# A change to a kernel

A Trainium2 kernel in raw Bass for eight cores. Each change is traced through the code before it is run; then its result is given, and at the end why.

## The inputs

The reference program's inputs, by name, type and shape, before any split over the cores:

~~~text
L0_attn_x: float32 [16, 1024, 256]
L0_attn_W_ret: float32 [256, 256]
L0_attn_b_ret: float32 [256]
L0_attn_ln1_scale: float32 [256]
L0_attn_ln1_bias: float32 [256]
L0_attn_W1: float32 [256, 1024]
L0_attn_b1: float32 [1024]
L0_attn_W2: float32 [1024, 256]
L0_attn_b2: float32 [256]
L0_attn_ln2_scale: float32 [256]
L0_attn_ln2_bias: float32 [256]
L0_ffn_W_fc: float32 [1024, 256]
L0_ffn_ln_w: float32 [1024]
L0_ffn_ln_b: float32 [1024]
L0_ffn_W_proj: float32 [256, 1024]
~~~

## The kernel

This version passes the check below. Parts that the changes do not touch are left out, as marked.

~~~python
from contextlib import ExitStack
import concourse.bass as bass
from concourse import mybir
F32 = mybir.dt.float32
F16 = mybir.dt.float16
U32 = mybir.dt.uint32
ALU = mybir.AluOpType
ACT = mybir.ActivationFunctionType
AX_X = mybir.AxisListType.X
P = 128
H = 256
F = 1024
KC = H // P
FC = F // P
# ... lines 15 to 17 left out
NG = 4
LAG, LAG2 = 3, 3
EARLY, EARLY1 = 2, 1
SQ = 5
WARM_START, WARM_X0, WARM_PARTS, WARM_RET, WARM_SUMS, WARM_XHAT = 1, 1, 1, 2, 1, 2
NORM_SCALE = 2.0 ** 10
PART_SCALE = 2.0 ** 14
GATE_SCALE = 2.0 ** 6
EPS = 1e-5
COLUMNS, _next = {}, 0
for _name, _width in (("b_ret", KC), ("s1", KC), ("bias1", KC), ("b1", FC), ("ln_w", FC), ("ln_b", FC)):
    COLUMNS[_name] = (_next, _next + _width)
    _next += _width
N_COLUMNS = _next
ROWS = ("s1", "bias1", "b2", "s2", "bias2")
S_RET, S_W1, S_W1_RAW, S_B1, S_BIAS1, S_W2, S_LNW, S_LNB = range(8)
S_GELU = S_W1_RAW
W1_FIRST = slice(0, F // 4)
W1_REST = (slice(F // 4, F // 2), slice(F // 2, F))
# ... lines 37 to 49 stand in the diff
VARIANCE_AT, CENTRE_AT, OUT_AT = 1, 2, {2: (3, 3), 3: (3,)}
OUT_FIRST_AT = (1, 2)
PARTS_AT = 6
def preln_retention_ffn_ternary_kernel(nc, x, W_ret, W1, W2, W_fcT, W_projT, columns, b_rows, out):
    B, S, _ = x.shape
    BLOCKS = B * S // TOK
    assert S == 2 * TOK and BLOCKS == 4
    LAST = BLOCKS - 1
    X1_BY_VECTOR = (0,)
    TAIL = range(1, BLOCKS)
    x_flat = x.rearrange("b s d -> (b s) d")
    out_flat = out.rearrange("b s d -> (b s) d")
    with ExitStack() as ctx:
        def sb(name, shape, dt=F32):
            return ctx.enter_context(nc.sbuf_tensor(name, shape, dt))
        def sem(name):
            return ctx.enter_context(nc.semaphore(name))
        wret_hi, wret_lo = sb("wret_hi", [P, KC, H], F16), sb("wret_lo", [P, KC, H], F16)
# ... lines 68 to 74 left out
        bret_half, b1_full, gate_col = sb("bret_half", [P, KC]), sb("b1_full", [P, FC]), sb("gate_col", [P, FC])
        rows = sb("rows", [P, len(ROWS), H])
# ... lines 77 to 79 left out
        s1_row, hbias_row, b2_row, s2_row, bias2_row = (rows[:, n] for n in range(len(ROWS)))
# ... lines 81 to 92 left out
        ret_scale, w1_scale, w2_scale, gate_back, lnb_back = (
            sb(n, [P, 1]) for n in ("ret_scale", "w1_scale", "w2_scale", "gate_back", "lnb_back"))
        lnb_scaled, rest = sb("lnb_scaled", [P, FC]), sb("rest", [P, 2 * FC])
# ... lines 96 to 121 left out
        parts = wret_raw[:].rearrange("p c n -> p (c n)").bitcast(F16).rearrange("p (c m) -> p c m", m=P)
# ... lines 123 to 141 left out
        def transposed_to(last_x2=False):
            return [bank[:].rearrange("p t d -> p (t d)") for bank in acc] if last_x2 else [bank[:] for bank in front]
        def totals_of(b, n):
            return (acc[0][:, 0] if b == LAST - 1 else front[0])[:, n * TILES:(n + 1) * TILES]
        b1_sums, w2_sums, abs_sums_all = acc[1][:, 0, 0:FC], acc[1][:, 0, FC:FC + 3], acc[0][:, 0, 0:2]
        loaded = {n: sem(f"loaded_{n}") for n in ("W_ret", "W1", "W2", "W_fc", "W_proj0", "W_proj1", "cols", "rows")}
        constants = sem("constants")
        sums_ret, sums_w1, sums_w2, sums_abs = (sem(n) for n in ("sums_ret", "sums_w1", "sums_w2", "sums_abs"))
        squares_w1 = sem("squares_w1")
        totals_ret, totals_w1, totals_w2, totals_abs = (
            sem(n) for n in ("totals_ret", "totals_w1", "totals_w2", "totals_abs"))
        dve_setup = sem("dve_setup")
        ret_scaled, w1_scaled, w2_scaled = sem("ret_scaled"), sem("w1_scaled"), sem("w2_scaled")
        b1_products, b1_ready = sem("b1_products"), sem("b1_ready")
        wret_hi_done, w1_hi_done, w2_hi_done = sem("wret_hi_done"), sem("w1_hi_done"), sem("w2_hi_done")
        wret_lo_done, w1_lo_done, w2_lo_done = sem("wret_lo_done"), sem("w1_lo_done"), sem("w2_lo_done")
        w1_product_done, w1_lo_rest = sem("w1_product_done"), sem("w1_lo_rest")
        scales_done = sem("scales_done")
# ... lines 160 to 166 stand in the diff
        x_loaded, y_stored = [sem("x_loaded0"), sem("x_loaded1")], [sem("y_stored0"), sem("y_stored1")]
        bn_done = {n: sem(f"bn_done_{n}") for n in LN}
        st_ready = {n: sem(f"st_ready_{n}") for n in LN}
        eps_added = {n: sem(f"eps_added_{n}") for n in LN + ("g",)}
        rs_done = {n: sem(f"rs_done_{n}") for n in LN + ("g",)}
        x0_ready, xbias_ready = sem("x0_ready"), sem("xbias_ready")
        x0_transposed, x0_hi, x0_lo = sem("x0_transposed"), sem("x0_hi"), sem("x0_lo")
        gates_ready, tanh_ready, scan_ready = sem("gates_ready"), sem("tanh_ready"), sem("scan_ready")
        ret_back, hs_ready = sem("ret_back"), sem("hs_ready")
        xhat_ready, hmul_done, hres_ready = sem("xhat_ready"), sem("hmul_done"), sem("hres_ready")
        xh_transposed, xh_hi, xh_lo = sem("xh_transposed"), sem("xh_hi"), sem("xh_lo")
        up1, gelu1, g1_hi, g1_lo = sem("up1"), sem("gelu1"), sem("g1_hi"), sem("g1_lo")
        down1, z_ready = sem("down1"), sem("z_ready")
        zn_done, zmul_done, z_shifted, x1_ready = (sem(n) for n in ("zn_done", "zmul_done", "z_shifted", "x1_ready"))
        x2_ready, x1b_ready, gback_ready = sem("x2_ready"), sem("x1b_ready"), sem("gback_ready")
        x2_transposed, x2_hi, x2_lo = sem("x2_transposed"), sem("x2_hi"), sem("x2_lo")
        up2, gelu2 = sem("up2"), sem("gelu2")
        g2_hi, g2_lo, squared = sem("g2_hi"), sem("g2_lo"), sem("squared")
# ... lines 185 to 194 left out
        def back_at(k):
            return BACK_SECOND_AT if k == 0 else RET_AT
# ... lines 197 to 202 left out
        def statx_at(k):
            return {0: STATX0_AT, 1: STATX1_AT}.get(k, STATX_AT)
# ... lines 205 to 212 left out
        def runs(b):
            return 0 <= b < BLOCKS
# ... lines 215 to 217 left out
        def _(sp):
# ... lines 219 to 222 left out
            def weight(dst, src, name):
                sp.dma_start(dst, src.rearrange("(c p) d -> p c d", p=P)).then_inc(loaded[name], 16)
# ... lines 225 to 231 left out
            sp.dma_start(rows[:].rearrange("p n d -> p (n d)"), b_rows.partition_broadcast(P))\
                .then_inc(loaded["rows"], 16)
            for half in range(2):
                weight(wproj_raw[:, half * FC // 2:(half + 1) * FC // 2],
                       W_projT[half * F // 2:(half + 1) * F // 2, :], f"W_proj{half}")
            for k in range(-1, BLOCKS + 2):
                if runs(k + 3) and runs(k + 1):
                    sp.wait_ge(xbias_ready, nth(k + 1, 1, 1))
                    load(k + 3)
                if runs(k - 2):
# ... lines 242 to 247 left out
            for n, s in enumerate(y_stored):
                sp.wait_ge(s, sum(16 * TILES // store_tiles(b) for b in range(n, BLOCKS, 2)))
        @block.gpsimd
        def _(pool):
# ... lines 252 to 260 left out
            def inverse_root(n, b, negated=True):
                if n == "g":
                    pool.wait_ge(g_diff, nth(b, 1, 1))
                    pool.tensor_scalar(var_eps[n][:], mean_sq[:], EPS, EPS, ALU.add, ALU.max)\
                        .then_inc(eps_added[n], 1)
                else:
                    pool.wait_ge(st_ready[n], nth(b, 1, 1))
                    last = pool.tensor_scalar(var_eps[n][:], mv[n][:, :, 1], *VARIANCE[n], ALU.mult, ALU.add)
                    if negated:
                        last = pool.tensor_scalar(neg_mean[n][:], mv[n][:, :, 0], -1.0, None, ALU.mult)
                    last.then_inc(eps_added[n], 1)
                pool.wait_ge(eps_added[n], nth(b, 1, 1))
                pool.tensor_tensor(rstd[n][:], var_eps[n][:], expo[:], ALU.pow).then_inc(rs_done[n], 1)
                pool.wait_ge(rs_done[n], nth(b, 1, 1))
            def normalise(dst, src, n, done, first=0):
                for t in range(first, TILES):
                    last = pool.tensor_scalar(dst[:, t], src[:, t], neg_mean[n][:, t:t + 1],
                                              rstd[n][:, t:t + 1], ALU.add, ALU.mult)
                last.then_inc(done, 1)
            def over_tiles(row):
                return row[:, None, :].to_broadcast([P, TILES, H])
            def w1_scaled_part(part, kc):
                pool.tensor_scalar(w1_product[:, kc, W1_REST[part]], w1_raw[:, kc, W1_REST[part]],
                                   w1_inv[:, kc:kc + 1], None, ALU.mult).then_inc(w1_product_done, 1)
            def w1_low(part):
                cut = W1_REST[part]
                pool.wait_ge(w1_product_done, KC * (part + 1))
                for kc in range(KC):
# ... lines 289 to 294 stand in the diff
                pool.tensor_scalar(w2_scale[:], pow2[:, S_W2:S_W2 + 1], pow2[:, S_GELU:S_GELU + 1],
                                   PART_SCALE ** -2, ALU.mult, ALU.mult).then_inc(scales_done, 1)
                pool.tensor_scalar(gate_back[:], pow2[:, S_LNW:S_LNW + 1], 1.0 / GATE_SCALE, None, ALU.mult)\
                    .then_inc(scales_done, 1)
                pool.tensor_scalar(lnb_back[:], pow2[:, S_LNB:S_LNB + 1], 1.0 / GATE_SCALE, None, ALU.mult)\
                    .then_inc(scales_done, 1)
                for dst, name, at in ((gate_col, "ln_w", S_LNW), (lnb_scaled, "ln_b", S_LNB)):
# ... lines 302 to 308 stand in the diff
                inverse_root("g", b)
                pool.tensor_scalar(g_back[:], rstd["g"][:], gate_back[:, 0:1], None, ALU.mult)\
                    .then_inc(gback_ready, 1)
            def add_bias(b):
                pool.tensor_tensor(x_bias[:, b % 2], x_in[:, b % 2], over_tiles(bias2_row), ALU.add)\
                    .then_inc(xbias_ready, 1)
            def add_square(b, c):
                pool.wait_ge(squared, nth(b, FC, c + 1))
                if c > 1:
                    pool.wait_ge(sq_added, sq_count(b, c - 1))
                total = g_sum[b % 2][:, 1]
                pool.tensor_tensor(total, total, square[:, square_home(b, c)], ALU.add).then_inc(sq_added, 1)
            def first_bias(b):
                pool.wait_ge(st_ready["x"], nth(b, 1, 1))
                add_bias(b)
            def residual(b):
                pool.wait_ge(xhat_ready, nth(b, 1, 1))
                pool.tensor_tensor(h_res[:, b % 2], xhat[:], over_tiles(s1_row), ALU.mult).then_inc(hmul_done, 1)
# ... lines 327 to 329 left out
            def x2_out(b):
                inverse_root("1", b)
# ... lines 332 to 337 left out
            def pick_rows():
                pool.wait_ge(b1_ready, 1)
                for pick, base, step in ((pick_cs, P // 2 - 1, -1), (pick_bp, -P // 2, 1)):
                    pool.affine_select(out=pick, in_=ones[:], compare_op=ALU.is_ge, fill=0.0,
                                       base=base, pattern=[[0, P]], channel_multiplier=step).then_inc(picks_ready, 1)
            def z_normalised(k):
                inverse_root("z", k)
                normalise(x1_of[k], z, "z", zn_done)
            def z_multiplied(k):
                pool.wait_ge(zn_done, k)
                pool.tensor_tensor(x1_of[k], x1_of[k], over_tiles(s2_row), ALU.mult).then_inc(zmul_done, 1)
            def z_to_x1(k):
                pool.wait_ge(zmul_done, k)
                pool.tensor_tensor(x1_of[k], x1_of[k], x_bias[:, k % 2], ALU.add).then_inc(x1_ready, 1)
            def hidden_normalised(b):
                inverse_root("h", b)
                normalise(xhat, hs, "h", xhat_ready)
            def next_x(b):
                inverse_root("x", b)
                normalise(x0_of[b], x_in[:, b % 2], "x", x0_ready)
            def x1_out(k):
                z_normalised(k)
                z_multiplied(k)
# ... lines 361 to 369 stand in the diff
                hidden_normalised(2)
                next_x(3)
                for c in range(1, FC):
                    add_square(0, c)
                x1_out(1)
                first_bias(2)
                residual(2)
                x2_out(1)
                first_bias(3)
                hidden_normalised(3)
                gate_roots(0)
                add_row(0)
                add_row(1)
                x1_out(2)
                residual(3)
                x2_out(2)
                add_row(2)
            def second_layers():
# ... lines 388 to 397 left out
                for c in range(1, squares_added(LAST) + 1):
                    add_square(LAST, c)
                    if c == 1:
                        gate_roots(2)
                add_row(LAST)
                gate_roots(LAST)
            inverse_root("x", 0)
            normalise(x0, x_in[:, 0], "x", x0_ready, BY_VECTOR)
            pool.wait_ge(wret_lo_done, 1)
            pool.memset(parts, 0.0).then_inc(parts_zeroed, 1)
            next_x(1)
            pool.wait_ge(w1_scaled, 2)
            pool.wait_ge(sums_w1, KC)
            for kc in range(KC):
                w1_scaled_part(0, kc)
            w1_scaled_part(1, 0)
            inverse_root("h", 0, negated=False)
            pool.wait_ge(b1_ready, 1)
# ... lines 416 to 424 stand in the diff
            second_layers()
        @block.scalar
        def _(act):
            act.dma_start(cols[:], columns).then_inc(loaded["cols"], 16)
            act.wait_ge(constants, 2)
            act.activation(warm_act[:], ones[:, 0:1], ACT.Gelu_apprx_tanh)
            def high_parts(b, dst, transposed, done, banks=transposed_to()):
                for m in range(KC):
                    act.wait_ge(transposed, nth(b, KC, m + 1))
                    act.activation(dst[:, m], banks[m], ACT.Copy).then_inc(done, 1)
            def gates_tanh(b):
                for m in range(KC):
                    act.wait_ge(gates_ready, nth(b, KC, m + 1))
                    act.activation(front[m][:], front[m][:], ACT.Tanh, bias=bret_half[:, m:m + 1],
                                   scale=ret_scale[:, 0:1]).then_inc(tanh_ready, 1)
            def abs_sums_fc():
                act.wait_ge(loaded["W_fc"], 16)
                act.activation(scratch[0], wfc_raw[:].rearrange("p c d -> p (c d)"), ACT.Abs,
                               accum_out=abs_sum[:, 0:1]).then_inc(sums_abs, 1)
            def abs_sums_proj(half):
                act.wait_ge(loaded[f"W_proj{half}"], 16)
                act.activation(scratch[1][:, half * F:(half + 1) * F],
                               wproj_raw[:, half * FC // 2:(half + 1) * FC // 2].rearrange("p c d -> p (c d)"),
                               ACT.Abs, accum_out=abs_sum[:, 1 + half:2 + half]).then_inc(sums_abs, 1)
            def below(n, half):
                if (n, half) == (0, 0):
# ... lines 451 to 453 left out
                flat = raw[:, half * chunks:(half + 1) * chunks].rearrange("p c d -> p (c d)")
                dst = scratch[n][:, half * F:(half + 1) * F]
                act.activation(dst, flat, ACT.Sign, bias=nthr[:, n:n + 1], scale=-1.0).then_inc(signs_done, 1)
                act.wait_ge(signs_done, 2 * n + half + 1)
                act.activation(dst, dst, ACT.Relu).then_inc(below_done[n], 1)
            def w2_high(half):
                cut = slice(half * FC // 2, (half + 1) * FC // 2)
                act.activation(w2_hi[:, cut], w2_raw[:, cut], ACT.Copy, scale=part_inv[:, S_W2:S_W2 + 1])\
                    .then_inc(w2_hi_done, 1)
# ... lines 463 to 475 left out
                        if c_last + 1 <= squares_added(last):
                            act.wait_ge(sq_added, sq_count(last, c_last + 1))
                        else:
                            act.wait_ge(sq_totals, nth(last, 1, 1))
                act.activation(dst, ring[c % NG][:], ACT.Square).then_inc(squared, 1)
            def start_sum(b):
                if b >= 2:
                    act.wait_ge(g_totals, nth(b - 2, 1, 1))
                act.activation(g_sum[b % 2][:, 0], ring[0][:], ACT.Copy).then_inc(g_started, 1)
            def gelu_and_high(k, c):
                g = ring[c % NG]
                act.wait_ge(up1, nth(k, FC, c + 1))
                act.activation(g[:], g[:], ACT.Gelu_apprx_tanh, bias=b1_full[:, c:c + 1],
                               scale=w1_scale[:, 0:1]).then_inc(gelu1, 1)
                act.wait_ge(gelu1, nth(k, FC, c + 1))
                act.activation(g1T_hi[:, c], g[:], ACT.Copy, scale=part_inv[:, S_GELU:S_GELU + 1])\
                    .then_inc(g1_hi, 1)
            def step(k):
# ... lines 494 to 501 stand in the diff
                        gates_tanh(k + 1)
                    if (k, c) in BELOW_AT:
                        below(*BELOW_AT[k, c])
                    if c == GATES_AT and gates_in(k):
                        gates_tanh(k + 1)
                    if c == x2t_at(k) and k in (1, 2):
                        high_parts(k - 1, x2T[(k - 1) % 2][0], x2_transposed, x2_hi)
                for c in range(FC):
                    if k == 1:
                        second(k - 1, c)
                    if c == (XHAT_AT if k == 1 else 0) and runs(k + 1):
                        high_parts(k + 1, xhT_hi, xh_transposed, xh_hi)
            def second(b, c):
                gelu_second(b, c)
                if b == 0 and c == 0:
                    act.wait_ge(scales_done, 5)
                act.wait_ge(gelu2, nth(b, FC, c + 1))
                act.activation(g2T_hi[:, c], ring[c % NG][:], ACT.Copy, scale=gate_col[:, c:c + 1])\
# ... lines 520 to 531 left out
            act.wait_ge(loaded["W_ret"], 16)
            act.activation(square[:, 0], wret_raw[:].rearrange("p c n -> p (c n)"), ACT.Square,
                           accum_out=sq_sum[:, S_RET:S_RET + 1]).then_inc(sums_ret, 1)
            act.wait_ge(ret_scaled, 1)
            act.activation(wret_hi[:], wret_raw[:], ACT.Copy, scale=part_inv[:, S_RET:S_RET + 1])\
                .then_inc(wret_hi_done, 1)
            high_parts(0, x0T_hi, x0_transposed, x0_hi)
            act.wait_ge(loaded["W1"], 16)
            for kc in range(KC):
                act.activation(w1_junk[:, kc], w1_raw[:, kc], ACT.Square, accum_out=w1_sq[:, kc:kc + 1])\
                    .then_inc(sums_w1, 1)
            act.wait_ge(ret_scaled, 2)
            gates_tanh(0)
            act.wait_ge(loaded["W2"], 16)
            act.activation(w2_junk, w2_raw.rearrange("p c n -> p (c n)"), ACT.Square,
                           accum_out=sq_sum[:, S_W2:S_W2 + 1]).then_inc(sums_w2, 1)
            high_parts(1, x0T_hi, x0_transposed, x0_hi, ring_banks(0))
            act.wait_ge(w1_scaled, 2)
            for kc in range(KC):
# ... lines 551 to 561 stand in the diff
            second_layers()
        @block.vector
        def _(dve):
            count = [0]
            def go(instruction):
                count[0] += 1
                instruction.then_inc(dve_setup, 1)
            def settle():
                dve.wait_ge(dve_setup, count[0])
            def link(instruction):
                go(instruction)
                settle()
            def small_columns():
                dve.wait_ge(loaded["cols"], 16)
                for n, name in enumerate(("b1", "bias1", "ln_w", "ln_b")):
                    go(dve.tensor_reduce(out=small[:, n:n + 1], in_=column(name), axis=AX_X, op=ALU.max,
                                         apply_absolute_value=True))
                go(dve.tensor_tensor(s1_sq[:], column("s1"), column("s1"), ALU.mult))
                link(dve.tensor_scalar(bret_half[:], column("b_ret"), 0.5, None, ALU.mult))
                go(dve.tensor_tensor(sq_sum[:, S_B1:S_BIAS1 + 1], small[:, 0:2], small[:, 0:2], ALU.mult))
# ... lines 582 to 598 left out
            def retention_low():
                dve.wait_ge(wret_hi_done, 1)
                dve.scalar_tensor_tensor(wret_lo[:], wret_raw[:], part_inv[:, S_RET:S_RET + 1], wret_hi[:],
                                         ALU.mult, ALU.subtract).then_inc(wret_lo_done, 1)
            def w1_squares():
                dve.wait_ge(sums_w1, KC)
                link(dve.tensor_tensor(w1s_sq[:], w1_sq[:], s1_sq[:], ALU.mult))
                for n, src in ((S_W1, w1s_sq), (S_W1_RAW, w1_sq)):
                    dve.tensor_reduce(out=sq_sum[:, n:n + 1], in_=src[:], axis=AX_X, op=ALU.add)\
# ... lines 608 to 617 left out
            def hidden_sums():
                go(dve.tensor_copy(sq_all[:, S_W1_RAW:S_BIAS1 + 1], ring[2][:, 1:4]))
                go(dve.tensor_copy(w1s_total[:], ring[2][:, 0:1]))
            def hidden_scales():
# ... lines 622 to 624 left out
                settle()
                go(dve.tensor_copy(sq_all[:, S_W2:S_LNB + 1], w2_sums))
# ... lines 627 to 632 left out
            def thresholds():
                dve.wait_ge(totals_abs, 1)
                dve.tensor_scalar(thr[:], abs_sums_all, 0.5 / (H * F), 0.5e-6, ALU.mult, ALU.add)\
                    .then_inc(abs_read, 1)
                dve.wait_ge(abs_read, 1)
                dve.tensor_scalar(nthr[:], thr[:], -1.0, None, ALU.mult).then_inc(nthr_ready, 1)
            def w1_low():
                for kc in range(KC):
                    dve.wait_ge(w1_hi_done, kc + 1)
                    dve.scalar_tensor_tensor(w1_lo[:, kc, W1_FIRST], w1_raw[:, kc, W1_FIRST], w1_inv[:, kc:kc + 1],
                                             w1_hi[:, kc, W1_FIRST], ALU.mult, ALU.subtract).then_inc(w1_lo_done, 1)
            def w2_low(half):
                dve.wait_ge(w2_hi_done, half + 1)
                cut = slice(half * FC // 2, (half + 1) * FC // 2)
                dve.scalar_tensor_tensor(w2_lo[:, cut], w2_raw[:, cut], part_inv[:, S_W2:S_W2 + 1], w2_hi[:, cut],
                                         ALU.mult, ALU.subtract).then_inc(w2_lo_done, 1)
            def ternary(n, half):
                raw, dst = ((wfc_raw, qfc), (wproj_raw, qproj))[n]
                cut = slice(half * raw.shape[1] // 2, (half + 1) * raw.shape[1] // 2)
                flat, flat_dst = (t[:, cut].rearrange("p c d -> p (c d)") for t in (raw, dst))
# ... lines 653 to 674 stand in the diff
            def ternary_rows():
                dve.wait_ge(part_totals, 1)
# ... lines 677 to 684 stand in the diff
                for t in range(TILES):
                    last = dve.bn_aggr(mv[n][:, t], bn[n][:, t])
                last.then_inc(st_ready[n], 1)
            def moments(n, src):
                for t in range(TILES):
                    last = dve.bn_stats(bn[n][:, t], src[:, t])
                last.then_inc(bn_done[n], 1)
            def statistics(n, b, src):
                moments(n, src)
                aggregate(n, b)
            def moments_x(b):
                dve.wait_ge(x_loaded[b % 2], loads_of(b))
                moments("x", x_in[:, b % 2])
            def aggregate_x(b):
                if b > 0:
                    dve.wait_ge(x0_ready, nth(b - 1, 1, 1))
                aggregate("x", b)
            def normalise(b, dst, src, n, done, tiles=TILES):
                dve.wait_ge(rs_done[n], nth(b, 1, 1))
                for t in range(tiles):
                    last = dve.tensor_scalar(dst[:, t], src[:, t], mv[n][:, t, 0:1],
                                             rstd[n][:, t:t + 1], ALU.subtract, ALU.mult)
                last.then_inc(done, 1)
            def low_parts(b, dst_hi, dst_lo, hi_done, lo_done, banks=transposed_to()):
                for m in range(KC):
                    dve.wait_ge(hi_done, nth(b, KC, m + 1))
                    dve.tensor_tensor(dst_lo[:, m], banks[m], dst_hi[:, m], ALU.subtract).then_inc(lo_done, 1)
# ... lines 712 to 733 left out
            def variance_g(b):
                dve.wait_ge(sq_totals, nth(b, 1, 1))
                dve.wait_ge(g_means, nth(b, 2, 2))
                dve.scalar_tensor_tensor(mean_sq[:], totals_of(b, 1), 1.0 / F, mean2[:], ALU.mult, ALU.subtract)\
# ... lines 738 to 746 left out
            def finish_out(b, j):
# ... lines 748 to 751 left out
                    dve.wait_ge(y_stored[b % 2], 2 * 16 * (b // 2))
                for t in (2 * j, 2 * j + 1):
                    src = y[:, 0, t] if b == 0 else acc_of(b)[t // 2][:, t % 2]
                    dve.scalar_tensor_tensor(y[:, b % 2, t], src, g_back[:, t:t + 1],
                                             x1_of[b][:, t], ALU.mult, ALU.add).then_inc(y_ready, 1)
            def add_gates(b, c):
                if c == 1:
                    dve.wait_ge(g_started, nth(b, 1, 1))
                else:
                    dve.wait_ge(g_added, nth(b, FC - 1, c - 1))
                dve.wait_ge(squared, nth(b, FC, c + 1))
                total = g_sum[b % 2][:, 0]
                dve.tensor_tensor(total, ring[c % NG][:], total, ALU.add).then_inc(g_added, 1)
            def low_gates(b, c):
                if c == 0:
                    dve.wait_ge(g_started, nth(b, 1, 1))
                else:
                    dve.wait_ge(squared, nth(b, FC, c + 1))
                dve.scalar_tensor_tensor(g2T_lo[:, c], ring[c % NG][:], gate_col[:, c:c + 1],
# ... lines 771 to 776 stand in the diff
                                             h_res[:, k % 2, 2 * j:2 * j + 2], ALU.mult, ALU.add)\
                        .then_inc(z_ready, 1)
            def statistics_z(k):
                dve.wait_ge(z_ready, nth(k, 2, 2))
                statistics("z", k, z)
            def statistics_1(k):
                dve.wait_ge(x1_ready, nth(k, 1, 1))
                statistics("1", k, x1_of[k])
            def first_normalised(k):
                x1_k = x1_of[k]
                dve.wait_ge(st_ready["z"], nth(k, 1, 1))
                for t in range(TILES):
                    last = dve.scalar_tensor_tensor(x1_k[:, t], z[:, t], mv["z"][:, t, 0:1], s2_row,
                                                    ALU.subtract, ALU.mult)
                last.then_inc(z_shifted, 1)
                dve.wait_ge(z_shifted, X1_BY_VECTOR.index(k) + 1)
                dve.wait_ge(rs_done["z"], nth(k, 1, 1))
                dve.wait_ge(xbias_ready, nth(k, 1, 1))
                for t in range(TILES):
# ... lines 796 to 798 left out
            def second_layers():
                for b in TAIL:
                    for c in range(FC):
# ... lines 802 to 816 left out
                        if b > 1:
                            for j, at in enumerate(OUT_AT[b]):
                                if c == at:
# ... lines 820 to 828 left out
            def step(k):
# ... lines 830 to 833 left out
                for c in range(FC):
                    if runs(k):
                        dve.wait_ge(g1_hi, nth(k, FC, c + 1))
                        dve.scalar_tensor_tensor(g1T_lo[:, c], ring[c % NG][:], part_inv[:, S_GELU:S_GELU + 1],
                                                 g1T_hi[:, c], ALU.mult, ALU.subtract).then_inc(g1_lo, 1)
                    if c == X0T_AT and gates_in(k):
                        low_parts(k + 1, x0T_hi, x0T_lo, x0_hi, x0_lo)
                    if c == GATES_AT and gates_in(k):
                        scan(k + 1)
                    if k == 1 and c == X1_FIRST_AT:
                        first_normalised(k - 1)
                    if c == stat1_at(k) and runs(k - 1):
                        statistics_1(k - 1)
                    if k == LAST:
                        for j in range(2):
                            if c == OUT_FIRST_AT[j]:
                                finish_out(0, j)
                    if k == 0 and c == SCAN_SECOND_AT:
# ... lines 852 to 858 stand in the diff
                    if c == statx_at(k) and runs(k + 2):
                        moments_x(k + 2)
                        aggregate_x(k + 2)
                if k in (0, 2):
                    low_parts(k + 1, xhT_hi, xhT_lo, xh_hi, xh_lo)
                first_out(k)
                if k == 1:
                    for c in range(FC):
                        low_gates(k - 1, c)
                        if c > 0:
                            add_gates(k - 1, c)
                        if c == STATZ_FIRST_AT:
                            statistics_z(k)
                        if c == XHAT_AT:
                            low_parts(k + 1, xhT_hi, xhT_lo, xh_hi, xh_lo)
                        if c == PARTS_AT:
                            copy_parts()
                    ternary_rows()
# ... lines 877 to 881 left out
                for t in (2 * j, 2 * j + 1):
                    last = dve.bn_stats(bn["x"][:, t], x_in[:, 0, t])
            last.then_inc(bn_done["x"], 1)
            aggregate_x(0)
            retention_scale()
            normalise(0, x0, x_in[:, 0], "x", x0_first, BY_VECTOR)
            retention_low()
            low_parts(0, x0T_hi, x0T_lo, x0_hi, x0_lo)
            moments_x(1)
            aggregate_x(1)
            w1_squares()
            scan(0)
            w1_root()
            w1_scales()
            residual_in(0)
            low_parts(1, x0T_hi, x0T_lo, x0_hi, x0_lo, ring_banks(0))
            hidden_sums()
            normalise(0, xhat, hs, "h", xhat_ready)
# ... lines 900 to 906 stand in the diff
        @block.tensor
        def _(pe):
            def keep_warm(n, bank=acc[0][:].rearrange("p t d -> p (t d)")):
                for j in range(n):
                    pe.matmul(bank, warm[:, 0:P], warm[:], start=True, stop=True)
            def transposes(src, done, banks=transposed_to(), freed=None):
                for m in range(KC):
                    if freed is not None:
                        pe.wait_ge(y_ready, nth(freed, TILES, 2 * m + 2))
                    for t in range(TILES):
                        last = pe.transpose(banks[m][:, t * P:(t + 1) * P], src[:, t, m * P:(m + 1) * P], ident[:])
                    last.then_inc(done, 1)
            def over_partitions(dst, src, done):
                pe.matmul(dst, ones[:], src, start=True, stop=True).then_inc(done, 1)
            def bias_products(c0, c1):
                for c in range(c0, c1):
                    for kc in range(KC):
                        last = pe.matmul(b1_sums[:, c:c + 1], w1_raw[:, kc, c * P:(c + 1) * P],
# ... lines 925 to 927 left out
            def products(dst, parts, first=True, last=True, **kw):
                for n, (lhsT, rhs) in enumerate(parts):
                    mm = pe.matmul(dst, lhsT, rhs, start=first and n == 0, stop=last and n == len(parts) - 1, **kw)
# ... lines 931 to 999 left out
            def totals(b, n):
# ... lines 1001 to 1008 left out
                for t in range(TILES):
                    for j, part in enumerate(parts_of):
# ... lines 1011 to 1025 left out
            def part_products():
                pe.wait_ge(xh_lo, nth(2, KC, KC))
                pe.wait_ge(parts_ready, 2)
                for c in range(FC):
                    last = pe.matmul(front[0][:, 0:H], parts[:, c], qproj[:, c], start=(c == 0), stop=(c == FC - 1))
                last.then_inc(part_sums, 1)
            def part_rows_out():
                pe.wait_ge(picks_ready, 2)
# ... lines 1034 to 1039 left out
            def step(k):
                for c in range(FC + LAG):
                    if c < FC and runs(k) and not (c < EARLY1 and starts_early(k)):
# ... lines 1043 to 1049 left out
                    if c >= LAG and runs(k):
                        if c == LAG and k == 2:
                            pe.wait_ge(centred, nth(k - 2, 1, 1))
                        if k == 0 and c == LAG:
                            pe.wait_ge(b1_ready, 1)
                            pe.wait_ge(abs_read, 1)
                        if k == 0 and (c - LAG) % (FC // 2) == 0:
                            pe.wait_ge(w2_lo_done, 1 + (c - LAG) // (FC // 2))
                        down_first(k, c - LAG)
                    if c == 0 and k == 2:
                        pe.wait_ge(ternary_rows_ready, 2)
                        for n in (1, 0):
                            totals(k - 2, n)
                    if c == X0T_AT and gates_in(k):
                        if k == 2:
                            pe.wait_ge(g_diff, nth(k - 2, 1, 1))
                        pe.wait_ge(x0_ready, nth(k + 1, 1, 1))
                        transposes(x0_of[k + 1], x0_transposed)
                    if c == GATES_AT and gates_in(k):
                        gates(k + 1)
                    if c == back_at(k) and runs(k + 1):
                        retention_back(k + 1)
                    if c == x2t_at(k) and k in (1, 2):
# ... lines 1073 to 1079 stand in the diff
                        pe.wait_ge(x2_lo, nth(1, KC, KC))
                        pe.wait_ge(xhat_ready, nth(3, 1, 1))
                        transposes(xhat, xh_transposed)
                    ahead = c - (FC + LAG - early(k))
                    if 0 <= ahead < early(k):
                        b = 0 if k == 1 else 1
                        if ahead == 0:
                            pe.wait_ge(x2_lo, nth(b, KC, KC))
                        up_second(b, ahead)
                if k == 1:
                    for c in range(early(k), FC + LAG2):
                        if c < FC:
                            up_second(k - 1, c)
                        if c >= LAG2:
                            if c == LAG2:
                                pe.wait_ge(z_ready, nth(k, 2, 2))
                            ahead = c - (FC + LAG2 - 1 - EARLY1)
                            if 0 <= ahead < EARLY1:
# ... lines 1098 to 1148 left out
            pe.wait_ge(loaded["W1"], 16)
            pe.wait_ge(loaded["cols"], 16)
# ... lines 1151 to 1173 left out
def kernel(**inputs):
# ... lines 1175 to 1183 left out
    shared["rows"] = np.concatenate([np.asarray(inputs[name]) for name in AS_ROWS])
# ... lines 1185 to 1192 left out
~~~

## The check

Each version is built for the chip and then run in the instruction-level simulator with its race detector on. The run must end, and the outputs must be finite and agree with the reference within bounds. A version can fail by a data race, a semaphore race, a deadlock, NaN or inf, wrong values, a read of memory that it has not written, or a refusal by the build. The simulator fills memory that was never written with NaN and refuses most reads of bytes that still belong to an earlier tile. The race detector takes semaphore waits and drains, with what follows from them, as order. Queue order serves between TensorE's matmuls and transposes, except in the row-tile case below; on another engine it does not order a compute instruction's write after an earlier compute instruction's read, whatever the distance. It also counts as data races, when nothing orders them, two engines on one PSUM bank and 32-partition quadrant, reads included; two matmuls from different row tiles of one tiling mode into one bank and quadrant; and two Pool instructions in which different Q7 cores both read or both write the same 16 partitions, the cores being counted from each operand's start partition. A wait on an engine's compute instruction covers its earlier compute instructions. Most reads of SBUF or PSUM bytes last written under another tensor's name are refused, padding included.

## Change 1, to the kernel above

~~~diff
--- before.py
+++ after.py
@@ -37,13 +37,13 @@
 X0T_AT, GATES_AT, STAT1_AT, RET_AT, X2T_AT = 1, 3, 2, 5, 6
 STATX_AT = 2
 XHAT_AT = 2
-TANH_SECOND_AT, SCAN_SECOND_AT, BACK_SECOND_AT, STATX0_AT = 1, 1, 4, 7
+TANH_SECOND_AT, SCAN_SECOND_AT, BACK_SECOND_AT, MOMENTS_SECOND_AT, STATX0_AT = 1, 1, 4, 3, 6
 WARM_SCAN, WARM_BACK = 3, 3
 ABS_TOTALS_AT = 1
 X1_FIRST_AT, STAT1_FIRST_AT, STATX1_AT, X2T_FIRST_AT = 1, 2, 7, 7
 STAT1_LATE_AT = 5
 BIAS_FIRST = 2
-BELOW_AT = {(0, 3): (0, 0), (0, 4): (0, 1), (1, 1): (1, 0), (1, 3): (1, 1)}
+BELOW_AT = {(0, 3): (0, 0), (0, 7): (0, 1), (1, 1): (1, 0), (1, 3): (1, 1)}
 BY_VECTOR = 3
 STATZ_FIRST_AT, STATZ_LAST_AT, STAT1_LAST_AT = 1, 0, 2
 X2T_SECOND_AT, X2T_LOW_AT = {1: 3, 2: 6}, {1: 3, 2: 5}
@@ -160,7 +160,8 @@
         rows_ready, abs_read, ternary_done = sem("rows_ready"), sem("abs_read"), sem("ternary_done")
         nthr_ready, signs_done = sem("nthr_ready"), sem("signs_done")
         below_done = [sem("below_done0"), sem("below_done1")]
-        parts_zeroed, parts_ready, picks_ready = sem("parts_zeroed"), sem("parts_ready"), sem("picks_ready")
+        parts_zeroed, parts_split, parts_ready, picks_ready = (
+            sem(n) for n in ("parts_zeroed", "parts_split", "parts_ready", "picks_ready"))
         part_sums, parts_copied, part_totals, ternary_rows_ready = (
             sem(n) for n in ("part_sums", "parts_copied", "part_totals", "ternary_rows_ready"))
         x_first = [sem("x_first0"), sem("x_first1")]
@@ -289,6 +290,23 @@
                     pool.wait_ge(w1_hi_done, kc + 1)
                     pool.tensor_tensor(w1_lo[:, kc, cut], w1_product[:, kc, cut], w1_hi[:, kc, cut], ALU.subtract)\
                         .then_inc(w1_lo_rest, 1)
+            def three_parts():
+                pool.wait_ge(parts_zeroed, 1)
+                pool.wait_ge(scales_done, 5)
+                sources = [(src, n * P // 2, rest[:, n * FC:(n + 1) * FC])
+                           for n, src in enumerate((gate_col, lnb_scaled))]
+                for src, at, _ in sources:
+                    pool.tensor_scalar(parts[:, :, at], src[:], 1.0, None, ALU.mult).then_inc(parts_split, 1)
+                pool.wait_ge(parts_split, 2)
+                for src, at, left in sources:
+                    pool.tensor_tensor(left, src[:], parts[:, :, at], ALU.subtract).then_inc(parts_split, 1)
+                pool.wait_ge(parts_split, 4)
+                for _, at, left in sources:
+                    pool.tensor_scalar(parts[:, :, at + 1], left, 1.0, None, ALU.mult).then_inc(parts_split, 1)
+                pool.wait_ge(parts_split, 6)
+                for _, at, left in sources:
+                    pool.tensor_tensor(parts[:, :, at + 2], left, parts[:, :, at + 1], ALU.subtract)\
+                        .then_inc(parts_ready, 1)
             def output_scales():
                 pool.wait_ge(b1_ready, 1)
                 pool.wait_ge(loaded["cols"], 16)
@@ -302,7 +320,6 @@
                     pool.tensor_scalar(dst[:], column(name), ipow2[:, at:at + 1], GATE_SCALE * 2.0 ** -64,
                                        ALU.mult, ALU.mult).then_inc(scales_done, 1)
             def bias_rows():
-                pool.wait_ge(loaded["rows"], 16)
                 pool.tensor_scalar(s1_row, s1_row, 1.0 / NORM_SCALE, None, ALU.mult).then_inc(rows_ready, 1)
                 pool.tensor_tensor(hbias_row, hbias_row, b2_row, ALU.add).then_inc(rows_ready, 1)
             def gate_roots(b):
@@ -361,9 +378,11 @@
                 z_to_x1(k)
             def first_layers():
                 hidden_normalised(1)
+                output_scales()
                 next_x(2)
+                three_parts()
+                inverse_root("z", 0)
                 first_bias(1)
-                inverse_root("z", 0)
                 pick_rows()
                 x2_out(0)
                 residual(1)
@@ -416,9 +435,9 @@
             w1_low(0)
             w1_scaled_part(1, 1)
             w1_low(1)
-            output_scales()
+            pool.wait_ge(loaded["rows"], 16)
+            add_bias(0)
             bias_rows()
-            add_bias(0)
             pool.wait_ge(rows_ready, 2)
             residual(0)
             first_layers()
@@ -494,8 +513,6 @@
                 for c in range(FC):
                     if runs(k):
                         gelu_and_high(k, c)
-                    if k == 0 and c == 0:
-                        w2_high(1)
                     if c == X0T_AT and gates_in(k):
                         high_parts(k + 1, x0T_hi, x0_transposed, x0_hi)
                     if k == 0 and c == TANH_SECOND_AT:
@@ -551,11 +568,12 @@
                 act.activation(w1_hi[:, kc], w1_raw[:, kc], ACT.Copy, scale=w1_inv[:, kc:kc + 1])\
                     .then_inc(w1_hi_done, 1)
             abs_sums_fc()
-            abs_sums_proj(0)
+            for half in range(2):
+                abs_sums_proj(half)
             high_parts(0, xhT_hi, xh_transposed, xh_hi, ring_banks(2))
             act.wait_ge(w2_scaled, 1)
-            w2_high(0)
-            abs_sums_proj(1)
+            for half in range(2):
+                w2_high(half)
             act.wait_ge(b1_ready, 1)
             for k in range(BLOCKS):
                 step(k)
@@ -653,22 +671,6 @@
                 dve.wait_ge(below_done[n], half + 1)
                 dve.scalar_tensor_tensor(flat_dst, flat, thr[:, n:n + 1], scratch[n][:, half * F:(half + 1) * F],
                                          ALU.is_gt, ALU.subtract).then_inc(ternary_done, 1)
-            def three_parts():
-                dve.wait_ge(parts_zeroed, 1)
-                dve.wait_ge(scales_done, 5)
-                sources = [(src, n * P // 2, rest[:, n * FC:(n + 1) * FC]) for n, src in enumerate((gate_col, lnb_scaled))]
-                for src, at, _ in sources:
-                    go(dve.tensor_copy(parts[:, :, at], src[:]))
-                settle()
-                for src, at, left in sources:
-                    go(dve.tensor_tensor(left, src[:], parts[:, :, at], ALU.subtract))
-                settle()
-                for _, at, left in sources:
-                    go(dve.tensor_copy(parts[:, :, at + 1], left))
-                settle()
-                for _, at, left in sources:
-                    dve.tensor_tensor(parts[:, :, at + 2], left, parts[:, :, at + 1], ALU.subtract)\
-                        .then_inc(parts_ready, 1)
             def copy_parts():
                 dve.wait_ge(part_sums, 1)
                 dve.tensor_copy(part_rows, front[0][:, 0:H]).then_inc(parts_copied, 1)
@@ -677,8 +679,7 @@
                 dve.tensor_copy(cs_row[:], front[1][:, 0:H]).then_inc(ternary_rows_ready, 1)
                 dve.tensor_scalar(bp_row[:], front[1][:, H:2 * H], lnb_back[:, 0:1], None, ALU.mult)\
                     .then_inc(ternary_rows_ready, 1)
-            setup_parts = {(0, 0): [thresholds], (0, 2): [lambda: w2_low(1)], (0, 3): [three_parts],
-                           (0, 5): [lambda: ternary(0, 0)], (0, 6): [lambda: ternary(0, 1)],
+            setup_parts = {(0, 0): [thresholds], (0, 4): [lambda: ternary(0, 0)], (1, 0): [lambda: ternary(0, 1)],
                            (1, 4): [lambda: ternary(1, 0)], (1, 6): [lambda: ternary(1, 1)]}
             def aggregate(n, b):
                 dve.wait_ge(bn_done[n], nth(b, 1, 1))
@@ -771,6 +772,8 @@
                                          g2T_hi[:, c], ALU.mult, ALU.subtract).then_inc(g2_lo, 1)
             def first_out(k):
                 dve.wait_ge(hres_ready, nth(k, 1, 1))
+                if k == 0:
+                    dve.wait_ge(scales_done, 1)
                 for j in range(2):
                     dve.wait_ge(down1, nth(k, 2, j + 1))
                     dve.scalar_tensor_tensor(z[:, 2 * j:2 * j + 2], acc[j][:], w2_scale[:, 0:1],
@@ -852,7 +855,7 @@
                         scan(k + 1)
                     for part in setup_parts.get((k, c), ()):
                         part()
-                    if c == back_at(k) and runs(k + 1):
+                    if c == (MOMENTS_SECOND_AT if k == 0 else RET_AT) and runs(k + 1):
                         residual_in(k + 1)
                     if c == x2t_at(k) and k in (1, 2):
                         low_parts(k - 1, *x2T[(k - 1) % 2], x2_hi, x2_lo)
@@ -900,7 +903,8 @@
             w1_low()
             hidden_scales()
             low_parts(0, xhT_hi, xhT_lo, xh_hi, xh_lo, ring_banks(2))
-            w2_low(0)
+            for half in range(2):
+                w2_low(half)
             for k in range(BLOCKS):
                 step(k)
             second_layers()
@@ -1073,7 +1077,7 @@
                         pe.wait_ge(hs_ready, nth(k + 1, 2, 2))
                         pe.wait_ge(x2_ready, nth(k - 1, 1, 1))
                         transposes(x2, x2_transposed)
-                    if k == 0 and c == FC + LAG - 1:
+                    if k == 0 and c == FC + LAG - 2:
                         pe.wait_ge(xhat_ready, nth(1, 1, 1))
                         transposes(xhat, xh_transposed)
                     if k == 2 and c == FC + LAG - 2:
~~~

### Trace

1. The hunks in order.
 - Constants: `MOMENTS_SECOND_AT` = 3, `STATX0_AT` 7→6, and `below(0, 1)` moves from (0,4) to (0,7).
 - Semaphore `parts_split` is new.
 - `three_parts` moves from Vector to Pool (`parts`, `rest`, `gate_col`, `lnb_scaled`).
 - `bias_rows` loses its rows wait.
 - `first_layers`: `output_scales` and `three_parts` enter, and `inverse_root("z", 0)` goes before `first_bias(1)`.
 - Pool prologue: rows wait, `add_bias(0)`, `bias_rows`.
 - Scalar: `w2_high(1)` and `abs_sums_proj(1)` move ahead of step 0.
 - Vector: `three_parts` is gone, `ternary(0,0)` moves to (0,4), `ternary(0,1)` to (1,0), and `w2_low(1)` before step 0. `first_out(0)` waits `scales_done` ≥ 1, and `residual_in(1)` is at c=3.
 - Tensor: transposes of xhat(1) move from c=10 to c=9.

2. `three_parts` on Pool. `parts` is `wret_raw` viewed as F16: 512 fp32 give 1024 halves, so [P, 8, 128]. Columns `at` are 0 and 64, then at+1 and at+2, all below 128. Input `src[:]` is [P, 8], and `rest[:, 0:8]` and `[:, 8:16]` match. All operands are in SBUF and start at partition 0, so each Q7 core keeps its own 16 partitions. The memset is ordered by `parts_zeroed` ≥ 1.

3. Its counts. Stage one increments `parts_split` to 2, stage two waits 2 and reaches 4, stage three waits 4 and reaches 6, stage four waits 6 and raises `parts_ready` to 2. Each read of `left` or of a fresh column follows the wait covering its writer. Only Pool increments the semaphore. Multiplying by 1.0 with an F16 output rounds as the copy did, so the values stay.

4. Who used Vector's removed waits (`parts_zeroed` 1, `scales_done` 5, three `settle()`)? `bp_row` reads `lnb_back` on Vector. `ternary_rows` waits `part_totals`, which follows Tensor's `pe.wait_ge(parts_ready, 2)`, through `part_sums` and `copy_parts`. Pool's `parts_ready` comes after `lnb_back`, so the order follows. `low_gates(0, c)` reads `gate_col`, but it waits `g_started` or `squared`, and Scalar waited `scales_done` 5 in `second(0, 0)`. `finish_out` reads `g_back`, made by Pool much later. `first_out(0)` reads `w2_scale`, the first `scales_done` increment, and has its own new wait ≥ 1. The `settle()` calls may also have covered leftover `go` work of `hidden_scales`, whose middle lines are left out.

5. Does the new wait in `first_out(0)` form a cycle? Pool reaches `output_scales` after `hidden_normalised(1)`, which waits `st_ready["h"]` 2. That comes from Vector's `residual_in(1)` at (0,3), far before `first_out(0)`. No cycle.

6. Does `residual_in(1)` at Vector c=3 block Tensor's `retention_back(1)` at c=4? Before it Tensor issues the first-layer product for chunk 4 into ring[0], which wants chunk 0 freed, and `down_first(0, 1)`, which wants `g1_lo` 2. Vector has given 4 by then, `scan(1)` ran at c=1, and `w2_low` and `thresholds` (`abs_read`) ran earlier. Scalar reaches gelu chunk 3 without needing anything after Vector's c=3: `below(0, 0)` wants the thresholds from (0,0). The pair can proceed, as far as printed lines show.

7. Reuse by `residual_in(1)`: Pool's reads of `mv["h"]` for block 0 were finished before `rs_done["h"]` 1, and Vector waited on that in `normalise(0, xhat, ...)`. Block 0's hs was last read by Vector in `normalise(0, xhat, hs, ...)`; its `xhat_ready` 1 leads through Tensor's transposes and Scalar's `xh_hi` back to Vector's wait in `low_parts(0, xhT_hi, ...)`, ahead of step 0. The body of `residual_in` is left out.

8. Pool prologue. `add_bias(0)` reads `bias2_row`, and `pool.wait_ge(loaded["rows"], 16)` stands directly ahead, covering `bias_rows` too. The next instructions write `s1_row` and `hbias_row`, other slices. `rows_ready` 2 is waited before `residual(0)`.

9. An earlier `xbias_ready` 1 lets SP load block 2 over `x_in[:, 0]` earlier. Could Vector still be reading block 0 there? Pool's retained `pool.wait_ge(b1_ready, 1)` before the w1 low parts follows the prologue's `normalise(0, x0, x_in[:, 0], ...)` on Vector, and Pool's own tile is covered by add_bias's completion. The load is ordered after both.

10. `STATX0_AT` = 6: `moments_x(2)` waits that load and `aggregate_x(2)` waits `x0_ready` 2, given by `next_x(1)` in Pool's prologue. `next_x(2)` then gets `st_ready["x"]` 3 at Vector c=6, depending on nothing Pool issues later.

11. `inverse_root("z", 0)` before `first_bias(1)`: it waits `st_ready["z"]` 1, after `first_out(0)`. That needs `hres_ready` 1 (prologue), `scales_done` 1 and `down1`. Tensor at c=9 needs `xhat_ready` 2, already given. Who waits for `xbias_ready` 2? SP's load(3), used by `moments_x(3)` at (1,7). Vector's `first_normalised(0)` at (1,1) wants only `xbias_ready` 1 and `rs_done["z"]` 1 from Pool. No ring of waits.

12. Scalar: both `w2_high` calls follow `w2_scaled` 1, and `w2_low(half)` waits `w2_hi_done` half+1. Tensor's `w2_lo_done` waits of 1 at c=3 and 2 at c=7 hold. `abs_sums_proj(1)` waits its own load, which SP issues before its block loop. It writes `scratch[1][:, F:2F]` earlier than before; what `scratch` aliases is left out, so nothing can be decided there.

13. Ternary. `signs_done` runs (0,0), (0,1), (1,0), (1,1), giving thresholds 1, 2, 3, 4 in program order. Vector (0,4) wants `below_done[0]` 1, from Scalar (0,3). Vector (1,0) wants 2, from Scalar (0,7). Scalar's (0,7) needs no later Vector work. Is qfc complete for `up_second(0, 0)`? Tensor waits `x2_lo` for block 0, given by Vector at c=7 of step 1, after (1,0). `qproj` is unchanged.

14. Transposes at c=9: front banks last held block 1's retention output. `xhat_ready` 2 follows Pool, which follows Vector's read. Scalar's `high_parts(1, xhT_hi, ...)` waits `xh_transposed`, issued after Tensor's up products of c=7, so `xhT_hi` is not overwritten under them. Matmuls start and complete in program order, as the Trainium skill's TensorE page says, so that wait covers them. xhat's rewrite by Pool for block 1 followed `ret_back`, after the block 0 transposes.

15. Weighing: no printed line fails. The riskiest new access is `first_out(0)` reading `w2_scale` now that Pool writes it after `hres_ready`; `dve.wait_ge(scales_done, 1)` closes it. The remaining doubt is hidden aliasing of `scratch` and the w2 parts, and the hidden tail of `hidden_scales`. The version is expected to pass.

Verdict before the run: it passes the check (chance of passing: 80 in 100).

### Result

The version passed the check. It also gave the right result on a Trainium2 chip.

## Why change 1 passed

A near version failed with a data race:

~~~text
RaceCondition: Single-core race (core 0)
READ(w2_scale) without proper synchronization with prior op WRITE(w2_scale) which is Pool instruction #46, but this READ is only synchronized with Pool instructions through #45.
Prior Instruction I-162 :  PL TensorScalarPtr wait:S[loaded_cols]>=16 out=[dt.float32@w2_scale_set:[[1, 128], [1, 1]]] in=[dt.float32@pow2_set+5:[[8, 128], [1, 1]], dt.float32@pow2_set+2:[[8, 128], [1, 1]], 0.000000003725290298461914] op0=AluOpType.mult reverse0=False op1=AluOpType.mult reverse1=False apply_transpose=False is_tensor_scalar_addr=False is_scalar_tensor_tensor=False is_tensor_tensor_scan=False negate_second_output=False  update:S[scales_done]++1
[cut]
~~~

From that version to this one:

~~~diff
--- before.py
+++ after.py
@@ -773,4 +773,6 @@
             def first_out(k):
                 dve.wait_ge(hres_ready, nth(k, 1, 1))
+                if k == 0:
+                    dve.wait_ge(scales_done, 1)
                 for j in range(2):
                     dve.wait_ge(down1, nth(k, 2, j + 1))
~~~

The change moves `output_scales()` on Pool from ahead of `residual(0)` to behind `hidden_normalised(1)`. That was the easiest place to break. In the kernel before the change, Vector's `dve.wait_ge(hres_ready, nth(k, 1, 1))` in `first_out(0)` also covered `w2_scale`, since Pool wrote it earlier in program order. Vector's own `three_parts`, now removed, also waited `scales_done` 5.

After the move `hres_ready` 1 says nothing about `w2_scale`. The latest Pool work Vector is ordered after is likely the end of `hidden_normalised(1)`: `low_parts(1, xhT_hi, ...)` waits `xh_hi`, which follows the transposes and `xhat_ready` 2. The `w2_scale` write comes next on Pool. The near version's message fits: the READ is ordered through Pool #45, while I-162, the WRITE, is #46.

The message leaves the reader unnamed, but the two versions differ only in `if k == 0:` and `dve.wait_ge(scales_done, 1)` under it, before that read, in `first_out(0)`. The `w2_scale` write carries a `scales_done` increment, as I-162's `update:S[scales_done]++1` shows, and it is the first in the order of `output_scales`, so the value 1 suffices. The deciding rule, from the check's description, is that a wait on an engine's compute instruction covers its earlier compute instructions, never a later one. The wait makes no cycle: Pool reaches the write after `st_ready["h"]` 2, which `residual_in(1)` at c=3 supplies before `first_out(0)`.

The trace in hindsight. Steps 4 and 5 decided it: the first `scales_done` increment is `w2_scale`, `first_out(0)` waits for it, and no cycle follows. Step 1 is false in one detail: `abs_sums_proj(1)` already stood ahead of step 0, and it only moves earlier there, ahead of `high_parts(0, xhT_hi, ...)` and `w2_high(0)`. Only `w2_high(1)` moves out of step 0. Nothing in the verdict rests on this, and step 12 describes the move rightly.

Steps 4 (the tail of `hidden_scales`), 12 (aliases of `scratch`), 9 (which engine raises `b1_ready`) and 14 (which banks `retention_back` uses) rested on left-out lines. The pass settles these doubts for the simulator's race check, and the chip run gave the right result.

To carry over. When a compute producer moves later on its engine, or a consumer's block with its waits is removed, check for every value it writes whether each reader's remaining waits or drains cover, directly or through other engines' waits, a compute instruction at or after the new write. Here `hres_ready` stopped covering `w2_scale`.
